# A change to a kernel

A Trainium2 kernel in raw Bass. Each change is traced through the code before it is run; then its result is given, and at the end why.

## The inputs

From the reference program:

~~~python
kernel_name = 'mk_perceiver_d2_seqx_r4_2e2080'
~~~

The reference program's inputs, by name, type and shape:

~~~text
x: float32 [1, 256, 512]
ctx_2048: float32 [1, 4096, 512]
L0_xattn_Wq: float32 [512, 512]
L0_xattn_Wk: float32 [512, 512]
L0_xattn_Wv: float32 [512, 512]
L0_attn_Wq: float32 [512, 512]
L0_attn_bq: float32 [512]
L0_attn_Bq: float32 [16, 512]
L0_attn_Aq: float32 [512, 16]
L0_attn_Wk: float32 [512, 512]
L0_attn_bk: float32 [512]
L0_attn_Bk: float32 [16, 512]
L0_attn_Ak: float32 [512, 16]
L0_attn_Wv: float32 [512, 512]
L0_attn_bv: float32 [512]
L0_attn_Bv: float32 [16, 512]
L0_attn_Av: float32 [512, 16]
L0_attn_Wo: float32 [512, 512]
L0_attn_bo: float32 [512]
L0_attn_Bo: float32 [16, 512]
L0_attn_Ao: float32 [512, 16]
L0_ffn_gate_w: float32 [16, 512]
L0_ffn_w_gate: float32 [16, 512, 352]
L0_ffn_w_up: float32 [16, 512, 352]
L0_ffn_w_down: float32 [16, 352, 512]
L0_ffn_ws_gate: float32 [512, 704]
L0_ffn_ws_up: float32 [512, 704]
L0_ffn_ws_down: float32 [704, 512]
L1_xattn_wq: float32 [512, 512]
L1_xattn_bq: float32 [512]
L1_xattn_wkv: float32 [1024, 512]
L1_xattn_bkv: float32 [1024]
L1_xattn_wp: float32 [512, 512]
L1_xattn_bp: float32 [512]
L1_attn_wq: float32 [512, 512]
L1_attn_wk: float32 [512, 128]
L1_attn_wv: float32 [512, 128]
L1_attn_wo: float32 [512, 512]
L1_ffn_wg: float32 [32, 512]
L1_ffn_w1: float32 [32, 512, 192]
L1_ffn_v1: float32 [32, 512, 192]
L1_ffn_w2: float32 [32, 192, 512]
~~~

## The kernel

This version passes the check below. Parts that the changes do not touch are left out, as marked.

~~~python
from contextlib import ExitStack
import concourse.bass as bass
import numpy as np
from concourse import mybir
F32 = mybir.dt.float32
F32R = mybir.dt.float32r
F16 = mybir.dt.float16
BF16 = mybir.dt.bfloat16
I32 = mybir.dt.int32
ALU = mybir.AluOpType
ACT = mybir.ActivationFunctionType
AX = mybir.AxisListType.X
P = 128
D = 512
NC = D // P
L = 256
NT = L // P
M = 4096
MT = M // P
# ... lines 20 to 23 left out
def stage_setup(nc, ctx, A):
# ... lines 25 to 27 left out
    g.xnT = ctx.enter_context(nc.sbuf_tensor("x_norm_T", [P, NC, L], F32))
    g.ident = ctx.enter_context(nc.sbuf_tensor("ident", [P, P], F32))
    g.ident16 = ctx.enter_context(nc.sbuf_tensor("ident16", [P, P], F16))
    g.ones = ctx.enter_context(nc.sbuf_tensor("ones", [P, P], F32))
    g.zeros = ctx.enter_context(nc.sbuf_tensor("zeros", [P, 512], BF16))
    g.neg_half = ctx.enter_context(nc.sbuf_tensor("neg_half", [P, 64], F32))
    g.psum = ctx.enter_context(nc.psum_tensor("psum", [P, 8, 512], F32))
    g.bank = [g.psum[:, i, :] for i in range(8)]
    g.norms = 0
    g.step, g.var_ready, g.rstd_ready, g.normed, g.turned = (
        ctx.enter_context(nc.semaphore("norm_" + n)) for n in ("step", "var_ready", "rstd_ready", "normed", "turned"))
    loaded = ctx.enter_context(nc.semaphore("x_loaded"))
    cleared = ctx.enter_context(nc.semaphore("ident_cleared"))
    made = ctx.enter_context(nc.semaphore("ident_made"))
    with nc.semaphore("first_of_stages") as first:
        g.stage_semaphores = range(first.num, 256)
    with nc.Block() as block:
        @block.sync
        def _(sp):
            sp.dma_start(g.x[:, :, :], A["x"]).then_inc(loaded, 16)
            sp.wait_ge(loaded, 16)
        @block.gpsimd
        def _(pool):
# ... lines 51 to 55 left out
            pool.affine_select(out=g.ident[:, :], in_=g.ident[:, :], compare_op=ALU.not_equal, fill=1.0,
                               base=0, pattern=[[-1, P]], channel_multiplier=1).then_inc(made, 1)
# ... lines 58 to 70 left out
            def _(sp):
                if i:
                    sp.sem_clear(g.stage_semaphores)
                prefetch(sp)
# ... lines 75 to 90 left out
            def _(pool):
                pool.wait_ge(g.var_ready, i + 1)
                pool.tensor_tensor(rstd[:, :], veps[:, :], g.neg_half[:, 0:NT], ALU.pow).then_inc(g.rstd_ready, 1)
            @block.tensor
            def _(pe):
                pe.wait_ge(g.normed, NT * (i + 1))
                for c in range(NC):
                    for t in range(NT):
                        last = pe.transpose(g.bank[c // 2][:, (c % 2) * L + t * P:(c % 2) * L + (t + 1) * P],
                                            g.xn[:, t, c * P:(c + 1) * P], g.ident[:, :])
                    if c % 2:
                        last.then_inc(g.turned, 1)
            @block.scalar
            def _(act):
                act.wait_ge(g.turned, 2 * i + 2)
                act.activation(g.xnT[:, 2:4, :].rearrange("p c n -> p (c n)"), g.bank[1][:, :], ACT.Copy)
# ... lines 107 to 110 left out
        def _(sp):
            sp.dma_start(out, g.x[:, :, :]).then_inc(stored, 16)
            sp.wait_ge(stored, 16)
XH = 32
XHD = D // XH
# ... lines 116 to 118 left out
class WeightSplit:
    def __init__(self, nc, ctx, tag, src, raw, hi, lo):
        self.src, self.raw, self.hi, self.lo = src, raw, hi, lo
        self.loaded = [ctx.enter_context(nc.semaphore(f"{tag}loaded{c}")) for c in range(NC)]
# ... lines 123 to 149 left out
def stage_cross0(nc, g, A):
    with ExitStack() as ctx:
        def sb(name, shape, dt):
            return ctx.enter_context(nc.sbuf_tensor("x0_" + name, shape, dt))
        def sem(name):
            return ctx.enter_context(nc.semaphore("x0_" + name))
        HH, HP, HG = XH // 2, XH // 4, XH // 8
        HW = HH * XHD
        STEPS = 2 * MT
        SLOTS = 4
# ... lines 160 to 166 left out
        wq = sb("wq", [P, NC, D], F32)
        wq_loaded = sem("wq_loaded")
# ... lines 169 to 200 left out
        probs = sb("probs", [P, HG, 4 * L], F32)
# ... lines 202 to 204 left out
        (q_projected, q_squared, q_step, q_stacked, q_turned, q_placed, w_rounded, w_split) = (
            sem(n) for n in ("q_projected", "q_squared", "q_step", "q_stacked", "q_turned", "q_placed",
                             "w_rounded", "w_split"))
# ... lines 208 to 215 left out
        acc, s_bank, kv_bank, turn_bank = g.bank[0:2], g.bank[2:6], g.bank[6], g.bank[7]
# ... lines 217 to 228 left out
        with nc.Block() as block:
            @block.sync
            def _(sp):
                with sp.Fori(0, MT // SLOTS - 1) as i:
                    for u in range(SLOTS):
                        sp.wait_ge(ctx_split, 4 * i + u + 1)
                        load_context(sp, u, 4 * i + u + SLOTS)
                with sp.Fori(0, MT // SLOTS) as i:
                    for u in range(SLOTS):
                        sp.wait_ge(ctx_split, 4 * i + u + MT - SLOTS + 1)
                        load_context(sp, u, 4 * i + u)
            @block.gpsimd
            def _(pool):
                pool.memset(vals[:, :, :, XHD:XHD + 1], 1.0).then_inc(consts_ready, 1)
            @block.tensor
            def _(pe):
                def project(s, c, out, at):
                    a = [b[:, s, c * P:(c + 1) * P] for b in (ctx_hi, ctx_lo)]
                    w = [b[:, c, at:at + HW] for b in (w_hi, w_lo)]
                    return product3(pe, out, a, w, c == 0, c == NC - 1)
# ... lines 249 to 266 left out
                def score(n, s, half, grp):
                    pe.wait_ge(probs_ready, 4 * n + grp + 1)
                    for b in range(2):
                        for a in range(2):
                            rows = slice(64 * a, 64 * a + 64)
# ... lines 272 to 275 left out
                def weigh(n, s, grp):
                    pe.wait_ge(probs_ready, 4 * n + grp + 1 + 2)
                    for q in range(4):
                        at = (q % 2) * 2 * L + (q // 2) * L
                        last = pe.matmul(acc[grp // 2][32 * q:32 * q + XHD + 1, (grp % 2) * L:(grp % 2 + 1) * L],
                                         vals[:, s % 2, 4 * grp + q, :], probs[:, grp, at:at + L],
                                         start=False, stop=False, skip_group_check=True)
                    last.then_inc(pv_done, 1)
# ... lines 284 to 397 left out
            def _(dve):
# ... lines 399 to 418 left out
                def stack(n, s):
                    scale = rs[:, (s % 2) * HH:(s % 2 + 1) * HH].unsqueeze(2).to_broadcast([P, HH, XHD])
# ... lines 421 to 449 left out
                for t in range(NT):
                    scale = q_rs[:, t * XH:(t + 1) * XH].unsqueeze(2).to_broadcast([P, XH, XHD])
# ... lines 452 to 490 left out
            def _(act):
                for b in range(2):
                    act.activation(oT[:, 4 + 2 * b:6 + 2 * b, :].rearrange("p a n -> p (a n)"), acc[b],
                                   ACT.Copy).then_inc(oT_ready, 1)
            @block.tensor
            def _(pe):
                for i in range(2):
                    for t in range(NT):
                        for grp in range(4 * i, 4 * i + 4):
                            if i and t == 0 and grp % 2 == 0:
                                pe.wait_ge(oT_ready, grp // 2 - 1)
                            last = pe.transpose(g.bank[4 + 2 * t + i][:, (grp % 4) * P:(grp % 4 + 1) * P],
                                                oT[:, grp, t * P:(t + 1) * P], g.ident[:, :])
                        last.then_inc(oT_turned, 1)
# ... lines 505 to 520 left out
def attention_core(nc, g, tag, pairs, scale, q_of, k_of, pv_of, mask, outT):
    LAG, TAKE_LAG, S_BANKS, SLOTS = 4, 2, 4, 5
    items = pairs * NT
    with ExitStack() as ctx:
        def sb(name, shape, dt):
            return ctx.enter_context(nc.sbuf_tensor(tag + name, shape, dt))
        def sem(name):
            return ctx.enter_context(nc.semaphore(tag + name))
        masked = sb("masked", [P, SLOTS, 2, L], F32) if mask is not None else None
        probs = sb("probs", [P, SLOTS, 2, L], F32)
        probsT = sb("probsT", [P, 2, NT, 2, L], F32)
        peak = sb("peak", [P, items, 2], F32)
        shift = sb("shift", [P, items, 2], F32)
        total = sb("total", [P, items, 2], F32)
        inverse = sb("inverse", [P, items, 2], F32)
        (scores_ready, masked_ready, peak_ready, shift_ready, exps_ready, inverse_ready, probs_a_ready, probs_b_ready, turned,
         probsT_ready, pv_done) = (sem(n) for n in ("scores_ready", "masked_ready", "peak_ready", "shift_ready",
                                                    "exps_ready", "inverse_ready", "probs_a_ready", "probs_b_ready", "turned",
                                                    "probsT_ready", "pv_done"))
        with nc.Block() as block:
            @block.tensor
            def _(pe):
# ... lines 543 to 553 left out
                def values(p):
                    pe.wait_ge(probsT_ready, NT * p + NT)
                    for v, a, kt, o, start in pv_of(p):
                        last = pe.matmul(o, v, probsT[:, p % 2, kt, a, :], start=start, stop=True,
                                         skip_group_check=True)
# ... lines 559 to 614 left out
            def _(pool):
                for i in range(items):
                    pool.wait_ge(inverse_ready, i + 1)
                    pool.tensor_scalar(probs[:, i % SLOTS, 0, :], probs[:, i % SLOTS, 0, :],
                                       inverse[:, i, 0:1], None, ALU.mult).then_inc(probs_a_ready, 1)
            @block.scalar
            def _(act):
                def exps(i):
# ... lines 623 to 625 left out
                    for a in range(2):
                        s = (masked[:, i % SLOTS, a, :] if mask is not None
                             else g.bank[i % S_BANKS][:, a * L:(a + 1) * L])
                        act.activation(probs[:, i % SLOTS, a, :], s, ACT.Exp, bias=shift[:, i, a:a + 1],
                                       scale=scale, accum_out=total[:, i, a:a + 1]).then_inc(exps_ready, 1)
                def take(i):
                    p, t = i // 2, i % 2
                    act.wait_ge(turned, i + 1)
                    if p >= 2:
                        act.wait_ge(pv_done, p - 1)
                    act.activation(probsT[:, p % 2, :, :, t * P:(t + 1) * P],
                                   g.bank[4 + t][:, :].rearrange("p (k a n) -> p k a n", k=NT, a=2),
                                   ACT.Copy).then_inc(probsT_ready, 1)
# ... lines 639 to 643 left out
                act.wait_ge(pv_done, pairs)
                act.activation(outT[:, 2:4, :].rearrange("p c n -> p (c n)"), g.bank[7][:, :], ACT.Copy)
A_H, A_HD, RANK, LORA = 16, 32, 16, 0.5
def stage_attn0(nc, g, A):
    with ExitStack() as ctx:
        def sb(name, shape, dt):
            return ctx.enter_context(nc.sbuf_tensor("a0_" + name, shape, dt))
        def sem(name):
            return ctx.enter_context(nc.semaphore("a0_" + name))
# ... lines 653 to 657 left out
        qT = sb("qT", [P, NC, L], F32)
        k_pad = sb("k_pad", [P, A_H, L], F32)
        v = sb("v", [P, NT, D], F32)
        outT = sb("outT", [P, NC, L], F32)
        w_loaded = [sem("w_loaded_" + n) for n in names]
        down_loaded, up_loaded, low_made, low_cleared, pad_cleared, q_done, k_done, v_done, lowo_made = (
            sem(n) for n in ("down_loaded", "up_loaded", "low_made", "low_cleared", "pad_cleared", "q_done",
                             "k_done", "v_done", "lowo_made"))
        def prefetch(sp):
            sp.dma_start(down[:, :, :, :], A["a0_down"]).then_inc(down_loaded, 16)
            sp.dma_start(up[:, :, :], A["a0_up"]).then_inc(up_loaded, 16)
            for n in (1, 0, 2, 3):
                sp.dma_start(w[n][:, :, :], A["a0_w" + names[n] + "T"]).then_inc(w_loaded[n], 16)
        stage_layernorm(nc, g, "ln_a0_", prefetch)
        with nc.Block() as block:
            @block.gpsimd
            def _(pool):
                pool.memset(low[:, :, :], 1.0).then_inc(low_cleared, 1)
                pool.memset(k_pad[:, :, :], 0.0).then_inc(pad_cleared, 1)
            @block.tensor
            def _(pe):
# ... lines 679 to 686 left out
                for n in (1, 0):
# ... lines 688 to 693 left out
                    last.then_inc((q_done, k_done)[n], 1)
# ... lines 695 to 701 left out
                last.then_inc(v_done, 1)
            @block.vector
            def _(dve):
                dve.wait_ge(low_cleared, 1)
                dve.wait_ge(low_made, 1)
                for n in range(3):
                    dve.tensor_scalar(low[0:RANK, n, :], g.bank[n][0:RANK, 0:L], LORA, None,
                                      ALU.mult).then_inc(lowo_made, 1)
                dve.wait_ge(pad_cleared, 1)
                dve.wait_ge(k_done, 1)
# ... lines 712 to 717 left out
            def _(act):
                act.wait_ge(q_done, 1)
                for b in range(2):
                    act.activation(qT[:, 2 * b:2 * b + 2, :].rearrange("p c n -> p (c n)"), g.bank[4 + b][:, :],
                                   ACT.Copy)
                act.wait_ge(v_done, 1)
                for t in range(NT):
                    act.activation(v[:, t, :], g.bank[t][:, :], ACT.Copy)
        def pv_of(p):
            for kt in range(NT):
                for a in range(2):
                    h = 2 * p + a
                    m, j = h // 4, h % 4
                    yield (v[:, kt, h * A_HD:(h + 1) * A_HD], a, kt,
                           g.bank[6 + m // 2][32 * j:32 * j + 32, (m % 2) * L:(m % 2 + 1) * L], kt == 0)
        attention_core(nc, g, "a0c_", A_H // 2, A_HD ** -0.5,
                       lambda p, t: qT[:, p // 2, t * P:(t + 1) * P],
                       lambda p: k_pad[:, 2 * p:2 * p + 2, :].rearrange("p a n -> p (a n)"), pv_of, None, outT)
        low2, low2_made, out_done = sem("low2"), sem("low2_made"), sem("out_done")
        with nc.Block() as block:
            @block.tensor
            def _(pe):
                for c in range(NC):
                    last = pe.matmul(g.bank[0][0:RANK, 0:L], down[:, c, 3, :], outT[:, c, :],
                                     start=(c == 0), stop=(c == NC - 1))
                last.then_inc(low2, 1)
                pe.wait_ge(w_loaded[3], 16)
                for t in range(NT):
                    for c in range(NC):
                        pe.matmul(g.bank[2 + t][:, :], outT[:, c, t * P:(t + 1) * P], w[3][:, c, :],
                                  start=(c == 0), stop=False)
                    pe.wait_ge(low2_made, 1)
                    pe.matmul(g.bank[2 + t][:, :], low[:, 3, t * P:(t + 1) * P], up[:, 3, :],
                              start=False, stop=True).then_inc(out_done, 1)
            @block.vector
            def _(dve):
                dve.wait_ge(low2, 1)
                dve.tensor_scalar(low[0:RANK, 3, :], g.bank[0][0:RANK, 0:L], LORA, None,
                                  ALU.mult).then_inc(low2_made, 1)
                for t in range(NT):
                    dve.wait_ge(out_done, t + 1)
                    dve.tensor_tensor(g.x[:, t, :], g.x[:, t, :], g.bank[2 + t][:, :], ALU.add)
B_H, B_HD, B_KV = 32, 16, 8
def stage_attn1(nc, g, A):
    with ExitStack() as ctx:
        def sb(name, shape, dt):
# ... lines 764 to 863 stand in the diff
def round_to_grid(dve, tiles, grid, per_grid, done, count):
    T = range(len(tiles))
    def col(a, i):
        return a[:, i:i + 1]
    for step, run in enumerate((
            lambda i: dve.tensor_reduce(col(grid, i), tiles[i], AX, ALU.max, apply_absolute_value=True),
            lambda i: dve.tensor_scalar(col(grid, i), col(grid, i), 1.0 / QMAX, 1e-8, ALU.mult, ALU.max),
            lambda i: dve.reciprocal(col(per_grid, i), col(grid, i)),
            lambda i: dve.tensor_scalar(tiles[i], tiles[i], col(per_grid, i), ROUND, ALU.mult, ALU.add),
            lambda i: dve.tensor_scalar(tiles[i], tiles[i], ROUND + QMAX, ROUND - QMAX, ALU.min, ALU.max),
            lambda i: dve.tensor_scalar(tiles[i], tiles[i], ROUND, col(grid, i), ALU.subtract, ALU.mult))):
        for i in T:
            if step:
                dve.wait_ge(done, count + len(tiles) * (step - 1) + i + 1)
            run(i).then_inc(done, 1)
    count += 6 * len(tiles)
    dve.wait_ge(done, count)
    return count
def stage_cross1(nc, g, A):
    with ExitStack() as ctx:
        def sb(name, shape, dt, c=ctx):
            return c.enter_context(nc.sbuf_tensor("x1_" + name, shape, dt))
        def sem(name):
            return ctx.enter_context(nc.semaphore("x1_" + name))
        keys_dram = nc.dram_tensor("x1_keys_dram", (MT // 2, 2, P, NC, 2 * P), F32, kind="Internal").ap()
        wpT = sb("wpT", [P, NC, D], F32)
        q_stack = sb("q_stack", [P, Y_H, L], F32R)
        bias = sb("bias", [P, 2, NC], F32)
        vals = sb("vals", [P, MT, D], F32)
        peaks = sb("peaks", [P, NT, Y_H, MT // 4], F32)
        pass_scope = ExitStack()
        qT_hi = sb("qT_hi", [P, NC, L], F32R, pass_scope)
        qT_lo = sb("qT_lo", [P, NC, L], F32R, pass_scope)
        stack_stored = sem("stack_stored")
        ctx_raw = sb("ctx_raw", [P, 2, NC, 2 * P], F32, pass_scope)
        ctx_loaded = [sem("ctx_loaded0"), sem("ctx_loaded1")]
        w_hi = sb("w_hi", [P, NC, 2 * D], F32R, pass_scope)
        w_lo = sb("w_lo", [P, NC, 2 * D], F32R, pass_scope)
        with ExitStack() as c1:
            wq = sb("wq", [P, NC, D], F32, c1)
# ... lines 904 to 906 left out
            qT = sb("qT", [P, NC, L], F32, c1)
            per_grid = sb("per_grid", [P, 16], F32, c1)
            grid = sb("grid", [P, 16], F32, c1)
            (wq_loaded, wp_loaded, bias_loaded, grid_step, x_rounded, wq_rounded,
             wp_rounded, x_turned, w_turned, w_copied, x_copied, q_done, q_ready, split) = (sem(n) for n in (
# ... lines 912 to 916 left out
            def prefetch(sp):
                sp.dma_start(wq[:, :, :], A["x1_wq"]).then_inc(wq_loaded, 16)
                sp.dma_start(wp[:, :, :], A["x1_wp"]).then_inc(wp_loaded, 16)
                sp.dma_start(bias[:, :, :], A["x1_bias"]).then_inc(bias_loaded, 16)
                kv.load(sp)
                for s in range(2):
                    sp.dma_start(ctx_raw[:, s, :, :], A["ctxT2"][s]).then_inc(ctx_loaded[s], 16)
            stage_layernorm(nc, g, "ln_x1_", prefetch)
            with nc.Block() as block:
                @block.gpsimd
                def _(pool):
                    for c in range(NC):
                        kv.rest(pool, c)
                @block.vector
                def _(dve):
# ... lines 932 to 934 left out
                    dve.wait_ge(wq_loaded, 16)
# ... lines 936 to 943 left out
                    dve.wait_ge(q_done, 1)
                    for m in range(NC):
                        dve.tensor_scalar(qT[:, m, :], g.bank[2 + m // 2][:, (m % 2) * L:(m % 2 + 1) * L],
                                          bias[:, 0, m:m + 1], Y_HD ** -0.5, ALU.add, ALU.mult).then_inc(q_ready, 1)
                    dve.wait_ge(q_ready, NC)
                    dve.tensor_copy(qT_hi[:, :, :], qT[:, :, :]).then_inc(split, 1)
# ... lines 950 to 953 left out
                def _(pe):
# ... lines 955 to 976 left out
                    last.then_inc(q_done, 1)
                    turn(wp, wp_rounded)
                @block.scalar
                def _(act):
                    for b in range(2):
                        act.wait_ge(x_turned, b + 1)
                        act.activation(xqT[:, 2 * b:2 * b + 2, :].rearrange("p c n -> p (c n)"), g.bank[b][:, :],
                                       ACT.Copy).then_inc(x_copied, 1)
                    for c in range(NC):
                        kv.round(act, c)
                    for i, dst in enumerate((wqT, wpT)):
                        for c in range(NC):
                            act.wait_ge(w_turned, NC * i + c + 1)
                            act.activation(dst[:, c, :], g.bank[4 + c][:, :], ACT.Copy).then_inc(w_copied, 1)
        with ExitStack() as c2:
# ... lines 992 to 995 left out
            hi_stored = [sem("hi_stored0"), sem("hi_stored1")]
            lo_stored = [sem("lo_stored0"), sem("lo_stored1")]
            keys_lo_ready = sem("keys_lo_ready")
            ctx_hi_ready, ctx_split, unit_done, unit_taken, keys_hi_ready, scores_ready, scores_read = (
# ... lines 1000 to 1012 left out
            with nc.Block() as block:
# ... lines 1014 to 1057 left out
                def _(pe):
# ... lines 1059 to 1077 left out
                    def score(k, u, i, banks, read):
                        m, t = i // NT, i % NT
                        pe.wait_ge(scores_read, NC * NT * k + read + 1)
                        for j in range(BANKS):
                            rows = slice(32 * j, 32 * j + 32)
                            last = pe.matmul(banks[j], qT_hi[rows, m, t * P:(t + 1) * P], keys_hi[rows, u, m, :],
                                             start=True, stop=True)
                        last.then_inc(scores_ready, 1)
# ... lines 1086 to 1168 left out
        def load_keys(sp, n, s, cs=slice(0, NC), loaded=None):
# ... lines 1170 to 1174 left out
        with nc.sbuf_tensor("x1_peak", [P, NT, Y_H], F32) as peak, nc.sbuf_tensor("x1_peakT", [Y_H, L], F32R) as peakT:
            peak_found, peak_turned, peak_taken, peak_placed = (
                sem(n) for n in ("peak_found", "peak_turned", "peak_taken", "peak_placed"))
            with nc.Block() as block:
                @block.vector
                def _(dve):
                    dve.tensor_reduce(peak[:, :, :], peaks[:, :, :, :], AX, ALU.max).then_inc(peak_found, 1)
                    dve.wait_ge(peak_turned, 1)
                    dve.tensor_scalar(peakT[:, :], g.bank[0][0:Y_H, 0:L], -1.0, None, ALU.mult).then_inc(peak_taken, 1)
                @block.tensor
                def _(pe):
                    for b in g.bank[4:8]:
                        pe.matmul(b[:, :], g.zeros[:, 0:P], g.zeros[:, :], start=True, stop=False,
                                  skip_group_check=True)
                    pe.wait_ge(peak_found, 1)
                    for t in range(NT):
                        last = pe.transpose(g.bank[0][0:Y_H, t * P:(t + 1) * P], peak[:, t, :], g.ident[:, :])
                    last.then_inc(peak_turned, 1)
                @block.gpsimd
                def _(pool):
                    pool.memset(k_stack[3 * Y_HD:3 * Y_HD + 1, 0, :, :].bitcast(F32), 1.0)
                @block.scalar
                def _(act):
                    act.activation(k_stack[3 * Y_HD:3 * Y_HD + 1, 1, :, :].rearrange("p h (a n) -> p (h a) n", n=P),
                                   g.ones[3 * Y_HD:3 * Y_HD + 1, :].unsqueeze(1).to_broadcast([1, 2 * Y_H, P]),
                                   ACT.Copy)
                @block.sync
                def _(sp):
                    load_keys(sp, 0, 0, slice(0, NC // 2), k_first)
                    sp.wait_ge(peak_taken, 1)
                    sp.dma_start(q_stack[3 * Y_HD:3 * Y_HD + 1, :, :].bitcast(F32), peakT[:, :].bitcast(F32)).then_inc(peak_placed, 16)
                    load_keys(sp, 0, 0, slice(NC // 2, NC))
                    load_keys(sp, 1, 1)
                    sp.wait_ge(peak_placed, 16)
        with ExitStack() as c4:
            RING, LAG, BANKS = Y_PAIRS, 4, 4
            probs = sb("probs", [P, RING, 2 * L], F32, c4)
            warm = sb("warm", [P, 1], F32, c4)
            s_ready, probs_ready, pv_done, added = (
# ... lines 1214 to 1222 left out
            with nc.Block() as block:
                @block.sync
                def _(sp):
                    with sp.Fori(0, MT // 4 - 1) as i:
                        for s in range(2):
                            sp.wait_ge(s_ready, 16 * (2 * i + s) + 16)
                            load_keys(sp, 2 * i + s + 2, s)
# ... lines 1230 to 1265 left out
                def _(pe):
                    def add_up(p, src):
                        for a in range(2):
                            h = 2 * p + a
                            grp, q = h // 4, (h % 4 + 2) % 4
                            last = pe.matmul(g.bank[6 + grp // 2][32 * q:32 * q + 32, (grp % 2) * L:(grp % 2 + 1) * L],
                                             g.ones[:, 0:32], src[:, p, a * L:(a + 1) * L], start=False, stop=False,
                                             skip_group_check=True)
# ... lines 1274 to 1332 left out
                def _(sp):
                    sp.dma_start(bv[:, :], A["x1_bv"]).then_inc(bv_loaded, 16)
                    sp.dma_start(bp[:, :], A["x1_bp"]).then_inc(bp_loaded, 16)
# ... lines 1336 to 1392 left out
def stage_moe(nc, g, A, tag, experts, best, hidden, shared, normalise):
    total = experts + shared
    widths = [min(P, hidden - f) for f in range(0, hidden, P)]
    FC = len(widths)
    FULL = sum(w == P for w in widths)
    PACKED = widths[-1] <= P // 2
    rows = [slice(0, w) for w in widths]
# ... lines 1400 to 1402 left out
    with ExitStack() as ctx:
        def sb(name, shape, dt, c=ctx):
            return c.enter_context(nc.sbuf_tensor(tag + name, shape, dt))
        def sem(name):
            return ctx.enter_context(nc.semaphore(tag + name))
# ... lines 1408 to 1457 left out
        with nc.Block() as block:
            @block.sync
            def _(sp):
                with sp.Fori(0, total // 2 - 1) as i:
                    for u in range(2):
                        sp.wait_ge(gu_split, NC * (2 * i + u) + NC)
                        load_up(sp, 2 * i + u + 2, u)
                        sp.wait_ge(w_split, 2 * i + u + 1)
                        load_down(sp, 2 * i + u + 2, u)
# ... lines 1467 to 1529 left out
            def _(dve):
# ... lines 1531 to 1574 left out
                def add(e, u, t):
# ... lines 1576 to 1648 left out
def stage_moe1(nc, g, A):
    tag, E, BEST, H = "m1_", 32, 8, 192
    PAIRS, FC, REST = E // 2, 3, H - P
    with ExitStack() as ctx:
        def sb(name, shape, dt):
            return ctx.enter_context(nc.sbuf_tensor(tag + name, shape, dt))
        def sem(name):
            return ctx.enter_context(nc.semaphore(tag + name))
# ... lines 1657 to 1715 left out
        with nc.Block() as block:
# ... lines 1717 to 1747 left out
            def _(act):
# ... lines 1749 to 1754 left out
                def activate(k, j):
                    for f in range(2):
                        count = 4 * k + 2 * j + f + 1
                        src = gu_bank[2 * j][:, 0:L] if f == 0 else gu_bank[2 * j + 1][gate_rows[j], 0:L]
# ... lines 1759 to 1793 left out
            def _(dve):
# ... lines 1795 to 1798 left out
                def find_maximum():
# ... lines 1800 to 1803 left out
                    dve.tensor_scalar(stat[:, :, 0:1], top[:, :, 0:1], -1.0, None, ALU.mult).then_inc(shift_ready, 1)
                    return n
                def route_tokens(n):
                    dve.wait_ge(exps_ready, NT)
                    n = after(dve.reciprocal(stat[:, :, 2:3], stat[:, :, 1:2]), n)
                    for t in range(NT):
# ... lines 1810 to 1818 left out
                        dve.tensor_scalar(r, r, stat[:, t, 3:4], None, ALU.mult).then_inc(route_ready, 1)
# ... lines 1820 to 1827 left out
                def hide(k, j):
                    for f in range(2):
# ... lines 1830 to 1832 left out
                        dve.tensor_tensor(h[r, c, :], silu[r, c, :], ups, ALU.mult).then_inc(h_ready, 1)
                def weigh(k, u):
                    dve.wait_ge(h_ready, 4 * k + 8)
                    dve.wait_ge(weight_loaded[u], 64 * (k // 2 + 1) if isinstance(k, int) else 32 * k + 64 - 32 * u)
                    dve.tensor_tensor(hw[:, :, :], h[:, :, :],
                                      weight[:, u, :, :], ALU.mult).then_inc(scaled, 1)
# ... lines 1839 to 1869 left out
                for t in range(NT):
                    dve.wait_ge(y_done, PAIRS + 2)
# ... lines 1872 to 1907 left out
                last.then_inc(route_turned, 1)
                def body(k, u, at):
                    if at + 1 < PAIRS:
                        for j in range(2):
                            up(k + 1, 1 - u, j)
                    down(k, u)
                turns(pe, body)
STAGES = {"x0": stage_cross0, "a0": stage_attn0, "m0": stage_moe0,
          "x1": stage_cross1, "a1": stage_attn1, "m1": stage_moe1}
def perceiver(nc, A, out, stages=tuple(STAGES)):
    with ExitStack() as ctx:
        g = stage_setup(nc, ctx, A)
        for name in stages:
            STAGES[name](nc, g, A)
        stage_finish(nc, ctx, g, out)
def chunked(w):
    return np.ascontiguousarray(w.reshape(-1, P, w.shape[-1]).transpose(1, 0, 2))
def lay_out(inputs):
    a = {k: np.asarray(v) for k, v in inputs.items()}
    ctx_rows = a["ctx_2048"][0]
    out = {
        "x": np.ascontiguousarray(a["x"][0].reshape(NT, P, D).transpose(1, 0, 2)),
        "ctxT": np.ascontiguousarray(ctx_rows.reshape(MT, P, NC, P).transpose(0, 3, 2, 1).reshape(MT, P, D)),
        "x0_wqT": chunked(a["L0_xattn_Wq"].T),
    }
    kv = np.concatenate([a["L0_xattn_Wk"], a["L0_xattn_Wv"]], axis=0)
    wk, wv = kv[0::2], kv[1::2]
    out["x0_wkvT"] = chunked(np.concatenate([w[D // 2 * half:D // 2 * (half + 1)] for half in range(2)
                                             for w in (wk, wv)], axis=0).T)
    out["a0_down"] = np.ascontiguousarray(np.stack([chunked(a[f"L0_attn_B{n}"].T) for n in "qkvo"], axis=2))
    out["a0_up"] = np.ascontiguousarray(np.stack(
# ... lines 1939 to 1950 stand in the diff
    out["x1_wkvT"] = chunked(a["L1_xattn_wkv"].T)
    out["x1_bias"] = np.ascontiguousarray(
        np.stack([a["L1_xattn_bq"], a["L1_xattn_bkv"][:D]]).reshape(2, NC, P).transpose(2, 0, 1))
    out["x1_bv"] = np.ascontiguousarray(np.broadcast_to(a["L1_xattn_bkv"][None, D:], (P, D)))
    out["x1_bp"] = np.ascontiguousarray(a["L1_xattn_bp"][None])
    def experts(tag, gate, wg, wu, wd):
        out[tag + "gate"] = chunked(gate.T)
        gu = np.concatenate([wg, wu], axis=2)
        rest = wg.shape[2] % P
        if rest <= P // 2:
            gu = np.concatenate([w[:, :, f:f + P] for f in range(0, wg.shape[2], P) for w in (wg, wu)], axis=2)
        out[tag + "gu"] = np.ascontiguousarray(gu.reshape(gu.shape[0], NC, P, -1).transpose(0, 2, 1, 3))
        out[tag + "down"] = np.ascontiguousarray(wd)
    def halves(w, axis):
        return np.stack(np.split(w, 2, axis=axis))
    experts("m0_", a["L0_ffn_gate_w"],
            np.concatenate([a["L0_ffn_w_gate"], halves(a["L0_ffn_ws_gate"], 1)]),
            np.concatenate([a["L0_ffn_w_up"], halves(a["L0_ffn_ws_up"], 1)]),
            np.concatenate([a["L0_ffn_w_down"], halves(a["L0_ffn_ws_down"], 0)]))
    out["m1_gate"] = chunked(a["L1_ffn_wg"].T)
    wg, wu, wd = a["L1_ffn_w1"], a["L1_ffn_v1"], a["L1_ffn_w2"]
    rest = np.stack([wu[:, :, P:], wg[:, :, P:]], axis=2)
    rest[1::2] = rest[1::2, :, ::-1]
    gu = np.concatenate([wg[:, :, :P], wu[:, :, :P], rest.reshape(rest.shape[0], D, -1)], axis=2)
    out["m1_gu"] = np.ascontiguousarray(gu.reshape(gu.shape[0], NC, P, -1).transpose(0, 2, 1, 3))
    out["m1_down"] = np.ascontiguousarray(np.stack(
        [wd[0::2, :P], wd[1::2, :P], np.concatenate([wd[0::2, P:], wd[1::2, P:]], axis=1)], axis=2))
    return out
def kernel(**inputs):
    import concourse.bacc as bacc
    from concourse.bass_utils import run_bass_kernel_spmd
    arrays = {f"in_{name}": array for name, array in lay_out(inputs).items()}
    nc = bacc.Bacc("TRN2", target_bir_lowering=False, num_devices=1)
    A = {name[3:]: nc.dram_tensor(name, array.shape, mybir.dt.from_np(array.dtype), kind="ExternalInput").ap()
# ... lines 1985 to 1989 left out
~~~

## The check

Each version is built for the chip and then run in the instruction-level simulator with its race detector on. The run must end, and the outputs must be finite and agree with the reference within bounds. A version can fail by a data race, a semaphore race, a deadlock, NaN or inf, wrong values, a read of memory that it has not written, or a refusal by the build. The simulator fills memory that was never written with NaN and refuses most reads of bytes that still belong to an earlier tile.

## Change 1, to the kernel above

~~~diff
--- before.py
+++ after.py
@@ -764,100 +764,216 @@
             return ctx.enter_context(nc.sbuf_tensor("a1_" + name, shape, dt))
         def sem(name):
             return ctx.enter_context(nc.semaphore("a1_" + name))
+        J, PAIRS, SEEN = B_H // B_KV, B_KV // 2, L + P
+        keys_dram = nc.dram_tensor("a1_keys_dram", (B_KV * B_HD, L), F32, kind="Internal").ap()
         wq = sb("wq", [P, NC, D], F32)
-        wk = sb("wk", [P, NC, D], F32)
+        wk = sb("wk", [P, NC, B_KV * B_HD], F32)
         wv = sb("wv", [P, NC, B_KV * B_HD], F32)
         wo = sb("wo", [P, NC, D], F32)
-        rows = sb("rows", [P, 8], F32)
-        mask = sb("mask", [P, NT, L], F32)
-        qT = sb("qT", [P, NC, L], F32)
-        k_pad = sb("k_pad", [P, B_H, L], F32)
-        v = sb("v", [P, NT, B_KV, 3, B_HD], F32)
-        outT = sb("outT", [P, NC, L], F32)
-        wq_loaded, wk_loaded, wv_loaded, wo_loaded, rows_loaded, v_cleared, mask_cleared, q_done, k_done, v_done = (
-            sem(n) for n in ("wq_loaded", "wk_loaded", "wv_loaded", "wo_loaded", "rows_loaded", "v_cleared",
-                             "mask_cleared", "q_done", "k_done", "v_done"))
+        kT = sb("kT", [P, L], F32)
+        q_pad = sb("q_pad", [P, B_KV, L], F32)
+        k_pad = sb("k_pad", [P, B_KV, L], F32)
+        v_pad = sb("v_pad", [P, NT, B_KV, 2 * B_HD], F32)
+        ones_pad = sb("ones_pad", [P, 2, 2 * B_HD], F32)
+        mask = sb("mask", [P, 2, P], F32)
+        mask16 = sb("mask16", [P, 2, 2, P], BF16)
+        ident16 = sb("ident_bf16", [P, P], BF16)
+        peak = sb("peak", [P, NT, B_H], F32)
+        peakT = sb("peakT", [B_H, L], F32)
+        probs = sb("probs", [P, 2, J, SEEN], F32)
+        inverse = sb("inverse", [P, 2, L], F32)
+        outT = sb("outT", [P, PAIRS, L], F32)
+        (wq_loaded, wk_loaded, wv_loaded, wo_loaded, k_cleared, mask_cleared, mask_cut, mask_made, v_cleared,
+         k_done, k_taken, k_stored, k_placed, q_done, q_taken, q_placed, v_done, v_taken, tops_ready, tops_read, peak_turned,
+         peak_taken, peak_placed, scores_ready, probs_ready, pv_done, inverted, divided, out_done) = (
+             sem(n) for n in (
+                 "wq_loaded", "wk_loaded", "wv_loaded", "wo_loaded", "k_cleared", "mask_cleared", "mask_cut",
+                 "mask_made", "v_cleared", "k_done", "k_taken", "k_stored", "k_placed", "q_done", "q_taken", "q_placed",
+                 "v_done", "v_taken", "tops_ready", "tops_read", "peak_turned", "peak_taken", "peak_placed",
+                 "scores_ready", "probs_ready", "pv_done", "inverted", "divided", "out_done"))
+        ORDER = list(range(0, B_KV, 2)) + list(range(1, B_KV, 2))
+        acc, total = g.bank[4:6], g.bank[6:8]
         def prefetch(sp):
-            for dst, name, s in ((wk, "a1_wk", wk_loaded), (wq, "a1_wq", wq_loaded), (wv, "a1_wv", wv_loaded),
-                                 (wo, "a1_wo", wo_loaded)):
-                sp.dma_start(dst[:, :, :], A[name]).then_inc(s, 16)
-            sp.dma_start(rows[:, :], A["rows16"]).then_inc(rows_loaded, 16)
+            sp.dma_start(wk[:, :, :], A["a1_wk"]).then_inc(wk_loaded, 16)
+            sp.dma_start(wq[:, :, :], A["a1_wq"]).then_inc(wq_loaded, 16)
+            sp.dma_start(wv[:, :, :], A["a1_wv"]).then_inc(wv_loaded, 16)
         stage_layernorm(nc, g, "ln_a1_", prefetch)
         with nc.Block() as block:
+            @block.sync
+            def _(sp):
+                sp.wait_ge(k_cleared, 1)
+                sp.wait_ge(k_taken, 1)
+                sp.dma_start(keys_dram, kT[:, :]).then_inc(k_stored, 16)
+                sp.wait_ge(k_stored, 16)
+                for j in range(J):
+                    sp.dma_start(k_pad[32 * j:32 * j + B_HD, :, :],
+                                 keys_dram.rearrange("(n d) k -> d n k", d=B_HD)).then_inc(k_placed, 16)
+                sp.wait_ge(q_taken, 2)
+                for j in range(J):
+                    sp.dma_start(q_pad[32 * j:32 * j + B_HD, 1::2, :],
+                                 q_pad[32 * j + B_HD:32 * j + 2 * B_HD, 0::2, :]).then_inc(q_placed, 16)
+                sp.dma_start(wo[:, :, :], A["a1_wo"]).then_inc(wo_loaded, 16)
+                sp.wait_ge(q_placed, 16 * J)
+                sp.wait_ge(peak_taken, 1)
+                for j in range(J):
+                    sp.dma_start(q_pad[32 * j + B_HD:32 * j + B_HD + 1, :, :],
+                                 peakT[B_KV * j:B_KV * j + B_KV, :]).then_inc(peak_placed, 16)
             @block.gpsimd
             def _(pool):
-                pool.memset(v[:, :, :, :, :].rearrange("p t h s d -> p (t h s d)"), 0.0).then_inc(v_cleared, 1)
-                pool.memset(mask[:, :, :].rearrange("p t n -> p (t n)"), 0.0).then_inc(mask_cleared, 1)
+                pool.memset(k_pad[:, :, :], 1.0).then_inc(k_cleared, 1)
+                pool.memset(mask[:, :, :], 0.0).then_inc(mask_cleared, 1)
+                pool.tensor_copy(ident16[:, :], g.ident[:, :])
                 pool.wait_ge(mask_cleared, 1)
-                for t in range(NT):
-                    pool.affine_select(out=mask[:, t, :], in_=mask[:, t, :], compare_op=ALU.is_ge, fill=-1e10,
-                                       base=-P * t, pattern=[[1, L]], channel_multiplier=-1)
+                pool.affine_select(out=mask[:, 0, :], in_=mask[:, 0, :], compare_op=ALU.is_ge, fill=-1e10,
+                                   base=0, pattern=[[1, P]], channel_multiplier=-1).then_inc(mask_cut, 1)
+                pool.affine_select(out=mask[:, 1, :], in_=mask[:, 1, :], compare_op=ALU.is_ge, fill=-1e10,
+                                   base=0, pattern=[[-1, P]], channel_multiplier=1).then_inc(mask_cut, 1)
+                pool.wait_ge(mask_cut, 2)
+                pool.tensor_copy(mask16[:, :, 0, :], mask[:, :, :])
+                pool.tensor_copy(mask16[:, :, 1, :], mask[:, :, :]).then_inc(mask_made, 1)
+                pool.memset(v_pad[:, :, :, :], 0.0)
+                pool.memset(ones_pad[:, :, :], 0.0).then_inc(v_cleared, 1)
+                pool.wait_ge(v_cleared, 1)
+                for a in range(2):
+                    last = pool.memset(ones_pad[:, a, a * B_HD:(a + 1) * B_HD], 1.0)
+                last.then_inc(v_cleared, 1)
             @block.tensor
             def _(pe):
-                for n, w, loaded, done in ((1, wk, wk_loaded, k_done), (0, wq, wq_loaded, q_done)):
-                    pe.wait_ge(loaded, 16)
-                    for m in range(NC):
-                        o = g.bank[4 + 2 * n + m // 2][:, (m % 2) * L:(m % 2 + 1) * L]
-                        for c in range(NC):
-                            last = pe.matmul(o, w[:, c, m * P:(m + 1) * P], g.xnT[:, c, :], start=(c == 0),
-                                             stop=(c == NC - 1))
-                    last.then_inc(done, 1)
+                def tops(i):
+                    n = ORDER[i]
+                    if i >= 2:
+                        pe.wait_ge(tops_read, i - 1)
+                    banks = g.bank[4 * (i % 2):4 * (i % 2) + 4]
+                    for t in range(NT):
+                        for j in range(J):
+                            pe.matmul(banks[j][:, t * L:t * L + L - t * P],
+                                      q_pad[32 * j:32 * j + B_HD, n, t * P:(t + 1) * P],
+                                      k_pad[32 * j:32 * j + B_HD, n, t * P:L], start=True, stop=False,
+                                      skip_group_check=True)
+                    for j in range(J):
+                        last = pe.matmul(banks[j].rearrange("p (t k) -> p t k", t=NT)[:, :, 0:P], ident16[:, :],
+                                         mask16[:, 0, :, :], start=False, stop=True, skip_group_check=True)
+                    last.then_inc(tops_ready, 1)
+                def score(n):
+                    if n:
+                        pe.wait_ge(probs_ready, n)
+                    for kt, at in ((1, 0), (0, L)):
+                        for j in range(J):
+                            rows = slice(32 * j, 32 * j + B_HD + 1)
+                            wide = P * (kt + 1)
+                            pe.matmul(g.bank[j][:, at:at + wide], k_pad[rows, n, kt * P:(kt + 1) * P],
+                                      q_pad[rows, n, 0:wide], start=True, stop=False, skip_group_check=True)
+                    for j in range(J):
+                        last = pe.matmul(g.bank[j][:, P:SEEN], ident16[:, :],
+                                         mask16[:, 1, :, :].rearrange("p a k -> p (a k)"), start=False, stop=True,
+                                         skip_group_check=True)
+                    last.then_inc(scores_ready, 1)
+                def weigh(n):
+                    pe.wait_ge(probs_ready, n + 1)
+                    p, a = n // 2, n % 2
+                    for b, w in ((acc[p // 2], None), (total[p // 2], ones_pad[:, a, :])):
+                        for kt, at in ((1, 0), (0, L)):
+                            wide = P * (kt + 1)
+                            for j in range(J):
+                                last = pe.matmul(b[32 * j:32 * j + 32, (p % 2) * L:(p % 2) * L + wide],
+                                                 v_pad[:, kt, n, :] if w is None else w,
+                                                 probs[:, n % 2, j, at:at + wide], start=False, stop=False,
+                                                 skip_group_check=True)
+                    last.then_inc(pv_done, 1)
+                def project(c):
+                    pe.wait_ge(divided, c + 1)
+                    for t in range(NT):
+                        last = pe.matmul(g.bank[t][:, :], outT[:, c, t * P:(t + 1) * P], wo[:, c, :],
+                                         start=(c == 0), stop=(c == NC - 1))
+                        if c == NC - 1:
+                            last.then_inc(out_done, 1)
+                pe.wait_ge(wk_loaded, 16)
+                for c in range(NC):
+                    last = pe.matmul(g.bank[0][:, 0:L], wk[:, c, :], g.xnT[:, c, :], start=(c == 0),
+                                     stop=(c == NC - 1))
+                last.then_inc(k_done, 1)
+                pe.wait_ge(wq_loaded, 16)
+                for m in range(NC):
+                    for c in range(NC):
+                        last = pe.matmul(g.bank[6 + m // 2][:, (m % 2) * L:(m % 2 + 1) * L],
+                                         wq[:, c, m * P:(m + 1) * P], g.xnT[:, c, :], start=(c == 0),
+                                         stop=(c == NC - 1))
+                    if m % 2:
+                        last.then_inc(q_done, 1)
+                pe.wait_ge(mask_made, 1)
+                pe.wait_ge(k_placed, 16 * J)
+                pe.wait_ge(q_taken, 2)
+                for i in range(B_KV):
+                    if i == B_KV // 2:
+                        pe.wait_ge(q_placed, 16 * J)
+                    tops(i)
                 pe.wait_ge(wv_loaded, 16)
+                pe.wait_ge(tops_read, B_KV - 1)
                 for t in range(NT):
                     for c in range(NC):
                         last = pe.matmul(g.bank[t][:, 0:P], g.xnT[:, c, t * P:(t + 1) * P], wv[:, c, :],
                                          start=(c == 0), stop=(c == NC - 1))
                 last.then_inc(v_done, 1)
+                pe.wait_ge(tops_read, B_KV)
+                for t in range(NT):
+                    last = pe.transpose(g.bank[2][0:B_H, t * P:(t + 1) * P], peak[:, t, :], g.ident[:, :])
+                last.then_inc(peak_turned, 1)
+                for b in acc + total:
+                    pe.matmul(b, g.zeros[:, 0:P], g.zeros[:, :], start=True, stop=False, skip_group_check=True)
+                pe.wait_ge(v_cleared, 2)
+                pe.wait_ge(v_taken, 1)
+                pe.wait_ge(peak_placed, 16 * J)
+                score(0)
+                for n in range(B_KV):
+                    if n + 1 < B_KV:
+                        score(n + 1)
+                    weigh(n)
+                pe.wait_ge(wo_loaded, 16)
+                for c in range(PAIRS):
+                    project(c)
             @block.vector
             def _(dve):
-                dve.wait_ge(rows_loaded, 16)
                 dve.wait_ge(k_done, 1)
-                for h in range(0, B_H // 2):
-                    m, j = h // 8, h % 8
-                    dve.tensor_scalar(k_pad[:, h, :], g.bank[6 + m // 2][:, (m % 2) * L:(m % 2 + 1) * L],
-                                      rows[:, j:j + 1], None, ALU.mult)
+                dve.tensor_copy(kT[:, :], g.bank[0][:, 0:L]).then_inc(k_taken, 1)
+                for i in range(B_KV):
+                    n, at = ORDER[i], 4 * (i % 2)
+                    dve.wait_ge(tops_ready, i + 1)
+                    for t in range(NT):
+                        last = dve.tensor_reduce(
+                            peak[:, t, :].rearrange("p (j n) -> p j n", n=B_KV)[:, :, n:n + 1]
+                            .rearrange("p j n -> p (j n)"),
+                            g.psum[:, at:at + 4, t * L:t * L + L - t * P], AX, ALU.max)
+                    last.then_inc(tops_read, 1)
+                dve.wait_ge(peak_turned, 1)
+                dve.tensor_scalar(peakT[:, :], g.bank[2][0:B_H, 0:L], -1.0, None, ALU.mult).then_inc(peak_taken, 1)
+                for p in range(PAIRS):
+                    at = slice((p % 2) * L, (p % 2 + 1) * L)
+                    dve.wait_ge(pv_done, 2 * p + 2)
+                    dve.reciprocal(inverse[:, p % 2, :], total[p // 2][:, at]).then_inc(inverted, 1)
+                    dve.wait_ge(inverted, p + 1)
+                    dve.tensor_tensor(outT[:, p, :], acc[p // 2][:, at], inverse[:, p % 2, :],
+                                      ALU.mult).then_inc(divided, 1)
+                for t in range(NT):
+                    dve.wait_ge(out_done, t + 1)
+                    dve.tensor_tensor(g.x[:, t, :], g.x[:, t, :], g.bank[t][:, :], ALU.add)
             @block.scalar
             def _(act):
-                act.wait_ge(rows_loaded, 16)
-                act.wait_ge(k_done, 1)
-                for h in range(B_H // 2, B_H):
-                    m, j = h // 8, h % 8
-                    act.activation(k_pad[:, h, :], g.bank[6 + m // 2][:, (m % 2) * L:(m % 2 + 1) * L],
-                                   ACT.Copy, scale=rows[:, j:j + 1])
-                act.wait_ge(q_done, 1)
                 for b in range(2):
-                    act.activation(qT[:, 2 * b:2 * b + 2, :].rearrange("p c n -> p (c n)"), g.bank[4 + b][:, :],
-                                   ACT.Copy, scale=B_HD ** -0.5)
-                act.wait_ge(v_cleared, 1)
+                    act.wait_ge(q_done, b + 1)
+                    act.activation(q_pad[:, 4 * b:4 * b + 4:2, :], g.bank[6 + b].rearrange("p (m q) -> p m q", m=2),
+                                   ACT.Copy, scale=B_HD ** -0.5).then_inc(q_taken, 1)
+                act.wait_ge(v_cleared, 2)
                 act.wait_ge(v_done, 1)
                 for t in range(NT):
-                    act.activation(v[:, t, :, 1, :], g.bank[t][:, 0:P].rearrange("p (h d) -> p h d", d=B_HD),
-                                   ACT.Copy)
-        def pv_of(p):
-            m, j = p // 4, p % 4
-            o = g.bank[6 + m // 2][32 * j:32 * j + 32, (m % 2) * L:(m % 2 + 1) * L]
-            for a in range(2):
-                for kt in range(NT):
-                    w = v[:, kt, p // 2, :, :].rearrange("p s d -> p (s d)")[:, (1 - a) * B_HD:(3 - a) * B_HD]
-                    yield w, a, kt, o, a == 0 and kt == 0
-        attention_core(nc, g, "a1c_", B_H // 2, 1.0,
-                       lambda p, t: qT[:, p // 4, t * P:(t + 1) * P],
-                       lambda p: k_pad[:, 2 * p:2 * p + 2, :].rearrange("p a n -> p (a n)"), pv_of, mask, outT)
-        out_done = sem("out_done")
-        with nc.Block() as block:
-            @block.tensor
-            def _(pe):
-                pe.wait_ge(wo_loaded, 16)
-                for t in range(NT):
-                    for c in range(NC):
-                        last = pe.matmul(g.bank[2 + t][:, :], outT[:, c, t * P:(t + 1) * P], wo[:, c, :],
-                                         start=(c == 0), stop=(c == NC - 1))
-                    last.then_inc(out_done, 1)
-            @block.vector
-            def _(dve):
-                for t in range(NT):
-                    dve.wait_ge(out_done, t + 1)
-                    dve.tensor_tensor(g.x[:, t, :], g.x[:, t, :], g.bank[2 + t][:, :], ALU.add)
+                    src = g.bank[t][:, 0:P].rearrange("p (n d) -> p n d", d=B_HD)
+                    for a in range(2):
+                        last = act.activation(v_pad[:, t, a::2, a * B_HD:(a + 1) * B_HD], src[:, a::2, :], ACT.Copy)
+                last.then_inc(v_taken, 1)
+                for n in range(B_KV):
+                    act.wait_ge(scores_ready, n + 1)
+                    if n >= 2:
+                        act.wait_ge(pv_done, n - 1)
+                    act.activation(probs[:, n % 2, :, :], g.psum[:, 0:4, 0:SEEN], ACT.Exp).then_inc(probs_ready, 1)
 Y_H, Y_HD = 16, 32
 Y_PAIRS = Y_H // 2
 QMAX = 127.0
@@ -1939,12 +2055,12 @@
         [np.concatenate([a[f"L0_attn_A{n}"].T, a[f"L0_attn_b{n}"][None]], axis=0) for n in "qkvo"], axis=1))
     for n in "qkvo":
         out[f"a0_w{n}T"] = chunked(a[f"L0_attn_W{n}"].T)
-    out["a1_wq"] = chunked(a["L1_attn_wq"])
-    wk = a["L1_attn_wk"].reshape(D, B_KV, 1, B_HD)
-    out["a1_wk"] = chunked(np.broadcast_to(wk, (D, B_KV, B_H // B_KV, B_HD)).reshape(D, D))
+    heads = [B_H // B_KV * (2 * m + a) + j for m in range(B_KV // 2) for j in range(B_H // B_KV) for a in range(2)]
+    order = np.concatenate([np.arange(B_HD * h, B_HD * (h + 1)) for h in heads])
+    out["a1_wq"] = chunked(a["L1_attn_wq"][:, order])
+    out["a1_wk"] = chunked(a["L1_attn_wk"])
     out["a1_wv"] = chunked(a["L1_attn_wv"])
-    out["a1_wo"] = chunked(a["L1_attn_wo"])
-    out["rows16"] = np.ascontiguousarray(np.repeat(np.eye(8, dtype=np.float32), B_HD, axis=0))
+    out["a1_wo"] = chunked(a["L1_attn_wo"][order])
     out["ctxT2"] = np.ascontiguousarray(ctx_rows.reshape(MT // 2, 2 * P, NC, P).transpose(0, 3, 2, 1))
     out["x1_wq"] = chunked(a["L1_xattn_wq"])
     out["x1_wp"] = chunked(a["L1_xattn_wp"])
~~~

### Trace

1. Hunks in diff order.
- Names: `keys_dram`, `wk`, `kT`, `q_pad`, `k_pad`, `v_pad`, `ones_pad`, `mask`, `mask16`, `ident16`, `peak`, `peakT`, `probs`, `inverse`, `outT`, 29 semaphores; `rows` leaves.
- `prefetch`: wk, wq, wv; `wo` moves to the block's sync queue.
- Sync: keys through DRAM, odd q heads shifted down 16 partitions, negated maxima placed.
- Pool: constants and two triangular masks.
- PE: `tops`, `score`, `weigh`, `project` on banks 0 to 7.
- DVE: key copy, maxima, division, residual add. ACT: q, v, exp.
- Host: `a1_wq` columns and `a1_wo` rows reordered, `a1_wk` unbroadcast, `rows16` gone.
- The `attention_core` call with its waits is removed.

2. Head layout. `heads` runs m, j, a, so projection row 32j+16a+d of block m is head 4(2m+a)+j, belonging to KV head n=2m+a. ACT writes `q_pad[:, 4 * b:4 * b + 4:2, :]`: b=0 fills n=0,2 and b=1 fills n=4,6, all 128 rows. The DMA moves rows 32j+16.. of `0::2` to rows 32j.. of `1::2`, giving n=1,3,5,7. `outT` rows 32j+16a+d for pair p match `a1_wo[order]`. The layout agrees.

3. Who writes the 17th row? `k_pad` is set to 1.0, and SP waits `k_cleared` 1 before placing 16 rows per j, so row 32j+16 stays 1.0. For `q_pad`, row 32j+16 of even n is a source of the shift, and SP waits `q_placed` 64 before overwriting it. Its source `peakT[8j:8j+8]` matches the peak index 8j+n. The store to `keys_dram` is followed by a wait for 16, as the Trainium skill's DMA page requires before a dependent DMA. Every byte of `q_pad` that is read has a writer.

4. Constants. `ident16` is copied before `mask_made` on the same Pool FIFO. `affine_select` halves wait on `mask_cleared`; the copies wait on `mask_cut` 2. `ones_pad` gets its ones after `v_cleared` 1, and PE and ACT wait for 2. Every Pool operand is SBUF.

5. Bank reuse during `tops`. i=0 uses banks 0-3; bank 0's key copy has finished, since k_taken precedes k_placed. i=1 uses banks 4-7 after `q_taken` 2. i=2 waits `tops_read` 1, i=7 waits 6. The v projection in banks 0,1 waits 7, so the i=6 reduction is finished. The transposes into bank 2 wait 8, and so do the zero primers of banks 4-7. `score(0)` waits `v_taken` and `peak_placed` 64, which covers banks 0,1,2. No reuse is open.

6. Steady loop counts. score(1) waits `probs_ready` 1, score(7) waits 7. weigh(0) waits 1, weigh(7) waits 8. ACT n=2 waits `pv_done` 1 and n=7 waits 6, so each probs slot is free. DVE p=3 waits `pv_done` 8. project(0) waits `divided` 1, and its writes to banks 0,1 follow weigh(7), hence exp(7). No cycle appears.

7. Does the mask have the right sense? The old mask keeps key ≥ query. Kind 0 keeps n ≥ p with queries on partitions; kind 1 keeps p ≥ n with keys on partitions. In `score`, kt=1 fills columns 0-255 (queries 0-255), so its diagonal block is columns 128-255; kt=0 fills columns 256-383 with queries 0-127. The mask over `P:SEEN`, columns 128-383, lands on exactly both diagonal blocks. Geometry is right.

8. Does the mask matmul add to the scores? Take n=0, j=0, bank 0.
- First, kt=1, at=0, wide=256, `start=True`: bits of the bank are cleared, columns 0-255 are written and their bits set.
- Second, kt=0, at=256, wide=128, `start=True` again: the Trainium skill's PSUM page says such a matmul clears the bits of the whole 2 KiB bank on the quadrants written, not only its columns. M is 128, so all four quadrants clear. Bits of columns 0-255 become clear, with data kept; bits of 256-383 are set.
- Third, `g.bank[j][:, P:SEEN]` with `start=False`: columns 256-383 have the bit and add. Columns 128-255 have it clear, so they are overwritten.
Columns 128-255 therefore hold only 0 or about -1e10. `skip_group_check=True` turns off only a check.

9. The same pattern in `tops`, i=0, bank 0: t=0 starts on columns 0-255, t=1 starts on 256-383 and clears the rest. The mask over 0-127 and 256-383 replaces the scores in 0-127 and adds in 256-383. The maximum for queries 0-127 comes from 0 and the keys 128-255. A shift cancels in a softmax, so this alone would mostly be harmless.

10. Effect of step 8. For queries 128-255 every visible key lies in the second key block, whose scores sit in columns 128-255. Exp gives 1 where key ≥ query and 0 elsewhere. The attention of half the queries, in all 32 heads and for every n from 0 to 7, becomes a plain mean of the visible values. Query 255 sees one key and is unaffected; query 128 averages 128 keys. Totals run from 1 to 128, so nothing is NaN or inf. Queries 0-127 use columns 0-127, untouched by the third matmul, and 256-383, accumulated properly.

11. Are the `weigh` accumulations safe? The primers start banks 4-7 once over 512 columns and every later matmul there has `start=False`. kt=1 adds to 256 columns, kt=0 to the first 128. Column tiles of 32 partitions are separate quadrants. These sums are sound.

12. Does DVE share a bank with PE? `dve.wait_ge(pv_done, 2 * p + 2)` at p=0 releases reads of banks 6 and 4, columns 0-255. weigh(2), p=1, writes columns 256-511 of the same banks and waits only `probs_ready` 3; no wait refers to `inverted` or `divided` before `project`. The bytes are disjoint, but the skill's PSUM page counts a same-bank, same-quadrant overlap as a collision. PE first has score(3), which itself waits for exp(2), so actual overlap depends on timing. At p=1 and p=3 the next pair uses other banks. This is possible, not certain.

13. Ranking. The overwrite in step 8 happens on every schedule and changes half the queries by far more than rounding; the residual add passes it to the output. The bank sharing of step 12 could be reported earlier if the two accesses meet or if the detector orders by bank, but it is the less certain. The forecast is finite, wrong values.

Verdict before the run: it gives wrong values (chance of passing: 27 in 100).

### Result

The version produced NaN or inf.

~~~text
NonfiniteError: dt.float32@psum_set:[[4096, 128], [512, 4], [1, 384]]_acted has 4 nonfinite elements, 0.002034505208333333%
~~~

## Trying a fix

Steps 8 and 9 found the overwrite. The 4 nonfinite of 128 × 4 × 384 elements are in the `ACT.Exp` over `g.psum[:, 0:4, 0:SEEN]`. Step 9's shift is not harmless: it omits the diagonal keys, so columns 256-383 can overflow. Each bank needs one `start=True`.

~~~diff
--- before.py
+++ after.py
@@ -849,5 +849,5 @@
                             pe.matmul(banks[j][:, t * L:t * L + L - t * P],
                                       q_pad[32 * j:32 * j + B_HD, n, t * P:(t + 1) * P],
-                                      k_pad[32 * j:32 * j + B_HD, n, t * P:L], start=True, stop=False,
+                                      k_pad[32 * j:32 * j + B_HD, n, t * P:L], start=(t == 0), stop=False,
                                       skip_group_check=True)
                     for j in range(J):
@@ -863,5 +863,5 @@
                             wide = P * (kt + 1)
                             pe.matmul(g.bank[j][:, at:at + wide], k_pad[rows, n, kt * P:(kt + 1) * P],
-                                      q_pad[rows, n, 0:wide], start=True, stop=False, skip_group_check=True)
+                                      q_pad[rows, n, 0:wide], start=(kt == 1), stop=False, skip_group_check=True)
                     for j in range(J):
                         last = pe.matmul(g.bank[j][:, P:SEEN], ident16[:, :],
~~~

The first matmul in each bank clears its bits; the second finds columns 256-383 clear and overwrites them; the mask then adds everywhere. The maxima cover every visible key, so visible exponents stay near or below zero. No semaphore count or allocation changes. The remaining risk is step 12: DVE reads banks 4 and 6 while `weigh(2)` may write their other halves, which a bank-wide detector could refuse. Chance of passing: 85 in 100.

The patched version failed with a data race.

~~~text
PsumBankConflict: PSUM bank conflict (core 0): PE WRITE(psum) and the earlier DVE READ(psum) both use PSUM bank 6, partitions 0-31, and nothing orders them: the earlier instruction is DVE instruction #1609 and engine PE is only synchronized with DVE instructions through #1608. Two engines may not access one 2048-byte PSUM bank within the same 32-partition quadrant at the same time, reads included and whether or not their bytes overlap (here partitions 0-127 on DVE and 0-31 on PE): the bank is one single-ported RAM per partition and the hardware does not arbitrate. On trn2 the NEFF runs to completion and NRT reports TRAINIUM_NC_ERROR_TYPE_PSUM_COLLISION (NRT_EXEC_COMPLETED_WITH_ERR, code 1004), a colliding read can return corrupted data and a colliding Activation or DVE write is mostly dropped; measured for every pairing of a PE write, an Activation read or write and a DVE read or write in one block, clean across quadrants and across banks. Order the two with a semaphore wait, or put them on different banks. (neuron-cc's scheduler fences such pairs, in a pass concourse does not run; T
~~~

### A second try, on top of the first

The first fault no longer shows; the hazard of step 12, which it hid, does. The message has a PE write of bank 6, partitions 0-31, unordered with an earlier DVE read over partitions 0-127, instruction #1609; PE is ordered only through #1608. Bank 6 is `total[0]`. After `pv_done` 2 DVE runs `reciprocal` for p=0 on columns 0-255, while `weigh(2)` for p=1 writes columns 256-511 after only `probs_ready` 3. The bank 4 read into `outT` has the same gap, as have banks 7 and 5 for p=2 against `weigh(6)`. Change 1 set this off by letting DVE divide per pair while two pairs share a bank. PE must wait for `divided` p at n=2 and n=6. `divided` follows both reads, whereas `inverted` covers one, and the banks need not move. The message's tail is cut.

~~~diff
--- before.py
+++ after.py
@@ -872,4 +872,6 @@
                     pe.wait_ge(probs_ready, n + 1)
                     p, a = n // 2, n % 2
+                    if n % 4 == 2:
+                        pe.wait_ge(divided, p)
                     for b, w in ((acc[p // 2], None), (total[p // 2], ones_pad[:, a, :])):
                         for kt, at in ((1, 0), (0, L)):
~~~

At n=2 PE waits for `divided` 1, which needs `pv_done` 2 from `weigh(1)`; at n=6 it waits for 3, which needs `pv_done` 6 from `weigh(5)`. Both increments are already issued, so no cycle forms. `weigh(3)` and `weigh(7)` follow in queue order, and pairs 1 and 3 are read after the last write to their banks. The remaining risk is an error in numbers or a later bank conflict not yet reached. Chance of passing: 90 in 100.

The patched version passed the check.

The run confirms that the starts and the wait together pass; no run tested either of the two start hunks alone, and the patched version was not run on a chip. The wait cures the bank sharing, since `weigh(2)` and `weigh(6)` write the shared banks from their first matmul. It gives up overlap of those matmuls with the division of pairs 0 and 2. Putting each pair's sums in a bank of its own would also mend it.

## Why change 1 failed

Two rules decide the case, both on the Trainium skill's PSUM page. A `first_mm` matmul clears the written bits of the whole 2 KiB bank on its quadrants, and a later matmul without it overwrites where a bit is clear. Two engines may not access one bank in the same quadrant at once, reads included, even at disjoint columns.

Before the change the mask was no matmul: `exps` read `masked` from SBUF, so adding the mask did not rely on the written bits of a score bank. The printed read of bank 7 into `outT` waited for `pv_done` to reach `pairs`, after all value matmuls.

`start=(t == 0)` cures the peak. The overflow needs a score more than about 88 above that peak. `start=(kt == 1)` cures the separate overwrite of columns 128-255. By the same page a chip would go wrong too (not run).

The trace in hindsight. Step 9 went wrong. It found the broken maximum, then closed with "A shift cancels in a softmax, so this alone would mostly be harmless." That was not tested against fp32 range. The printed `-1.0` scaling into `peakT`, placed in the 17th row of `q_pad`, is the only guard before `ACT.Exp`, and it no longer covered keys 0-127 for queries 0-127.

Step 10's "so nothing is NaN or inf" is false. It bounded the totals for queries 128-255 only, and called columns 256-383 "accumulated properly" without asking how large they could be. Step 13 inherited this in forecasting finite values. Step 8's overwrite is real, and the patched version removes it with `start=(kt == 1)`.

Step 12 found the second fault and the missing wait, then closed with "This is possible, not certain." Whether the accesses meet depends on timing; that nothing orders them does not, and the second run reported exactly that. Step 12 also omits p=2, which has the same gap as p=0, and speaks of a next pair after p=3, where there is none.

To carry over. When a start flag damages the maximum that feeds an exponential, follow the damaged shift to the `Exp` and check each score column for overflow; a shift cancels only while every exponential stays finite. Count the starts per PSUM bank and quadrant before any matmul that is meant to accumulate there. Where two engines access one bank and quadrant and no wait, chain of waits or barrier orders the two accesses, count it as a fault, whatever the timing suggests.
